# A change to a kernel

A Trainium2 kernel in Tile. Each change is traced through the code before it is run; then its result is given, and at the end why.

## The inputs

From the reference program:

~~~python
kernel_name = 'mk_adj_resnorm_d4_adj_512_239d31'
~~~

The reference program's inputs, by name, type and shape:

~~~text
x: float32 [3327, 512]
adj: int32 [3327, 3327]
L0_gnn_W: float32 [8, 512, 64]
L0_gnn_a1: float32 [8, 64]
L0_gnn_a2: float32 [8, 64]
L1_gnn_W_self: float32 [512, 512]
L1_gnn_b_self: float32 [512]
L1_gnn_W_nb: float32 [512, 512]
L1_gnn_b_nb: float32 [512]
L1_gnn_W_comb: float32 [1024, 512]
L1_gnn_b_comb: float32 [512]
L2_gnn_W_nb: float32 [512, 512]
L2_gnn_b_nb: float32 [512]
L2_gnn_W_line: float32 [512, 512]
L2_gnn_b_line: float32 [512]
L3_gnn_W: float32 [4, 128, 128]
L3_gnn_a: float32 [4, 256]
~~~

## The kernel

This version passes the check below. Parts that the changes do not touch are left out, as marked.

~~~python
from contextlib import ExitStack
import concourse.bass as bass
import concourse.tile as tile
from concourse import mybir
from concourse.masks import make_identity
# ... lines 6 to 11 stand in the diff
U32 = mybir.dt.uint32
I16 = mybir.dt.int16
AF = mybir.ActivationFunctionType
ALU = mybir.AluOpType
AX = mybir.AxisListType
PSUM = bass.MemoryType.PSUM
DRAM = bass.MemoryType.DRAM
P = 128
BIG = 1e30
EPS = 1e-5
GAT_ALPHA = 0.2
SAGE_ALPHA = 0.01
KEEP = 64.0
@with_exitstack
def general_path(
    ctx: ExitStack,
    tc: tile.TileContext,
    x: bass.AP,
    adj: bass.AP,
    l0_w: bass.AP,
    l0_a1: bass.AP,
    l0_a2: bass.AP,
    l1_w_self: bass.AP,
    l1_b_self: bass.AP,
# ... lines 36 to 46 left out
):
    nc = tc.nc
    N, D = x.shape
    NB = (N + P - 1) // P
    NP = NB * P
# ... lines 52 to 55 left out
    const = ctx.enter_context(tc.tile_pool(name="const", bufs=1))
    dram = ctx.enter_context(tc.tile_pool(name="dram", bufs=1, space=DRAM))
# ... lines 58 to 86 left out
    def load_block(t, src, b):
        if src is not x:
# ... lines 89 to 102 left out
    def layernorm_store(fin, y, b, dst):
        st = fin.tile([P, 6], F32, name="st")
        nc.vector.bn_stats(st, y)
        mv = fin.tile([P, 2], F32, name="mv")
        nc.vector.bn_aggr(mv, st)
        rs = fin.tile([P, 1], F32, name="rs")
        nc.gpsimd.tensor_scalar(rs, mv[:, 1:2], EPS, 1.0, ALU.add, ALU.mult)
        nc.gpsimd.tensor_tensor(rs, rs, mhalf, ALU.pow)
        o = fin.tile([P, D], F32, name="o")
        nc.vector.tensor_scalar(o, y, mv[:, 0:1], rs, ALU.subtract, ALU.mult)
        if dst is not out:
# ... lines 114 to 117 left out
    def columns_to_rows(ps, pool, dst, cols, n):
        for c0 in range(0, n, P):
            k = min(P, n - c0)
            pt = ps.tile([P, P], F32, name="pt_rows", tag="tr")
            nc.tensor.transpose(pt[:k, :], cols[:, c0:c0 + k], ident)
            sb = pool.tile([P, P], F32, name="sb_rows")
            nc.vector.tensor_copy(sb[:k, :], pt[:k, :])
            nc.sync.dma_start(dst[c0:c0 + k, :], sb[:k, :])
    def gat(lname, src, dst, H, OUT, load_weights, first):
        FUSED = OUT < P
        M = OUT + 1 if FUSED else OUT
        HM = H * M
        with ExitStack() as lay:
            keep = lay.enter_context(tc.tile_pool(name=lname + "keep", bufs=1))
# ... lines 132 to 137 left out
            if first:
# ... lines 139 to 142 left out
            with tc.tile_pool(name=lname + "pw", bufs=1) as wp, \
                    tc.tile_pool(name=lname + "px", bufs=3) as xp, \
                    tc.tile_pool(name=lname + "pp", bufs=2, space=PSUM) as ps:
# ... lines 146 to 152 left out
                for b in range(NB):
# ... lines 154 to 167 left out
                    if first:
                        wb = xp.tile([P, H, M], F32, name="wb")
                        nc.vector.tensor_copy(wb[:, :, :OUT], pw)
                        if FUSED:
                            nc.gpsimd.memset(wb[:, :, OUT:M], 1.0)
# ... lines 173 to 177 left out
            with ExitStack() as pa:
                one = pa.enter_context(tc.tile_pool(name=lname + "a1", bufs=1))
                two = pa.enter_context(tc.tile_pool(name=lname + "a2", bufs=2))
# ... lines 181 to 184 left out
                for b in range(NB):
                    ab = two.tile([P, NP], I32, name="ab")
                    load_adj(ab, b)
                    mneg = one.tile([P, NP], BF16, name="mneg", bufs=1 if first else 2)
                    if first:
# ... lines 190 to 194 left out
                        near = one.tile([P, NP], BF16, name="near")
                        nc.vector.tensor_scalar(near, cum, KEEP, 2.0, ALU.is_le, ALU.add)
                        code = two.tile([P, NP], BF16, name="code")
                        nc.vector.tensor_mul(code, near, m)
# ... lines 199 to 215 left out
            with tc.tile_pool(name=lname + "s", bufs=2) as sp, \
                    tc.tile_pool(name=lname + "sp", bufs=2, space=PSUM) as ps:
# ... lines 218 to 222 left out
                columns_to_rows(ps, sp, uv_d, uv.rearrange("p h s b -> p (h s b)"), H * 2 * NB)
                if first:
                    cols = sp.tile([P, 3, NB], F32, name="cols")
                    nc.vector.tensor_scalar(cols[:, 0, :], deg, 0.0, None, ALU.is_equal)
# ... lines 227 to 230 left out
                    columns_to_rows(ps, sp, rows_d, cols.rearrange("p s b -> p (s b)"), 3 * NB)
            with ExitStack() as pm:
                one = pm.enter_context(tc.tile_pool(name=lname + "m1", bufs=1))
                two = pm.enter_context(tc.tile_pool(name=lname + "m2", bufs=2))
                tp = pm.enter_context(tc.tile_pool(name=lname + "mt", bufs=4))
                fin = pm.enter_context(tc.tile_pool(name=lname + "mf", bufs=2))
                if first:
# ... lines 238 to 242 left out
                with tc.tile_pool(name=lname + "cp", bufs=1, space=PSUM) as ps:
# ... lines 244 to 251 left out
                G = 512 // M
                for b0, nb in chunks(7):
                    W = nb * P
# ... lines 255 to 260 left out
                    for h in range(H):
# ... lines 262 to 268 left out
                        for j in range(NB):
# ... lines 270 to 276 left out
                            nc.scalar.activation(tw, tw, AF.Exp)
                            for s in range(2):
                                nc.tensor.matmul(acc[:M, s, :hw], wh[:, j, h * M:(h + 1) * M],
# ... lines 280 to 284 left out
                        for s in range(2):
                            nc.tensor.matmul(acc[:M, s, :hw], colsum[:, h * M:(h + 1) * M],
                                             empty[:, s * hw:(s + 1) * hw], start=False, stop=True)
                        ot = two.tile([P, 7 * P], F32, name="ot")
                        nc.scalar.copy(ot[:M, :W].rearrange("p (s i) -> p s i", s=2), acc[:M, :, :hw])
# ... lines 290 to 300 left out
                        for q0 in range(0, nb, G):
                            n = min(G, nb - q0)
                            pt = ps.tile([P, G, M], F32, name="pt", tag="tr")
                            for q in range(n):
                                nc.tensor.transpose(pt[:, q, :], ot[:M, (q0 + q) * P:(q0 + q + 1) * P],
                                                    ident[:M, :M])
                            if FUSED:
                                nc.vector.reciprocal(rden[:, q0:q0 + n], pt[:, :n, OUT:M])
                            nc.vector.tensor_mul(hb[:, q0:q0 + n, h, :], pt[:, :n, :OUT],
                                                 rden[:, q0:q0 + n].to_broadcast([P, n, OUT]))
                    for q in range(nb):
# ... lines 312 to 316 left out
                        nc.scalar.activation(e, e, AF.Exp)
# ... lines 318 to 321 left out
    def aggregate(lname, src, dst, edge, rrow, load_weights, dense):
        with ExitStack() as lay:
            one = lay.enter_context(tc.tile_pool(name=lname + "1", bufs=1))
            two = lay.enter_context(tc.tile_pool(name=lname + "2", bufs=2))
            three = lay.enter_context(tc.tile_pool(name=lname + "3", bufs=3))
            fin = lay.enter_context(tc.tile_pool(name=lname + "f", bufs=2))
            pa = lay.enter_context(tc.tile_pool(name=lname + "pa", bufs=1, space=PSUM))
            ps = lay.enter_context(tc.tile_pool(name=lname + "ps", bufs=2, space=PSUM))
# ... lines 330 to 333 left out
            for b0, nb in chunks(4):
                W = nb * P
# ... lines 336 to 347 left out
                at = two.tile([P, DC, 4 * P], F32, name="at")
                for c in range(DC):
                    nc.vector.tensor_mul(at[:, c, :W], acc[:, c, :W], rr[:, :W])
# ... lines 351 to 356 left out
                dense(one, fin, ps, weights, b0, nb, at, xt, xr, dst)
# ... lines 358 to 367 left out
    def l0_weights(wp, xp):
        H, _, OUT = l0_w.shape
# ... lines 370 to 393 left out
    def l1_dense(one, fin, ps, weights, b0, nb, at, xt, xr, dst):
        ws, wn, wc, bc, bs = weights
        W = nb * P
        comb = one.tile([P, 2 * DC, 4 * P], F32, name="comb")
        for s, (w, v) in enumerate(((ws, xt), (wn, at))):
# ... lines 399 to 424 left out
    def l2_dense(one, fin, ps, weights, b0, nb, at, xt, xr, dst):
        wn, wl, bn, bl = weights
        for q in range(nb):
            z = []
            for name, w, bias, v in (("xj", wn, bn, at), ("xi", wl, bl, xt)):
# ... lines 430 to 436 left out
                z.append(zz)
# ... lines 438 to 442 left out
    def l3_weights(wp, xp):
        H, K, OUT = l3_w.shape
        Q = OUT // 4
        raw = wp.tile([P, H, 4, Q], F32, name="raw")
        nc.sync.dma_start(raw.rearrange("p h s q -> p h (s q)"), l3_w.rearrange("h p o -> p h o"))
        neg = wp.tile([P, H, 4, Q], F32, name="neg")
        nc.vector.tensor_scalar(neg, raw, -1.0, None, ALU.mult)
        w = wp.tile([P, DC, H, OUT], F32, name="w")
        r, i, j, k = range(4)
        table = (((raw, r), (raw, i), (raw, j), (raw, k)),
                 ((neg, i), (raw, r), (raw, k), (neg, j)),
                 ((neg, j), (neg, k), (raw, r), (raw, i)),
                 ((neg, k), (raw, j), (neg, i), (raw, r)))
        for c in range(4):
            for s in range(4):
                part, at = table[c][s]
                nc.vector.tensor_copy(w[:, c, :, s * Q:(s + 1) * Q], part[:, :, at, :])
        a = wp.tile([P, 2, H, OUT], F32, name="a")
        for s in range(2):
            nc.sync.dma_start(a[:, s], bass.AP(tensor=l3_a.tensor, offset=l3_a.offset + s * OUT,
                                               ap=[[0, P], [2 * OUT, H], [1, OUT]]))
        return w, a
    gat("l3", xs_d[2], out, l3_w.shape[0], l3_w.shape[2], l3_weights, False)
HEAVY = ((0, 9, 14, 120, 9, 3), (9, 18, 14, 120, 9, 3), (18, 27, 14, 120, 9, 3))
CAPS = (0, 19, 15, 13, 11, 10, 10, 9, 9, 8, 8, 7, 7, 7, 7, 7, 6, 6, 6, 6, 6, 6, 6, 6, 5, 5)
SLOTS = (0, 48, 40, 40, 32, 32, 32, 32, 32) + (24,) * 17
SEGMENTS = (0, 16, 12, 10, 9, 8, 8, 8, 7, 7, 7, 7, 7, 6, 6, 6, 6, 6, 6, 6, 6, 6, 6, 6, 6, 6)
GROUP = 4
SPAN = 10
LATE = 4
RANGE = 60.0
class EdgeList:
    def __init__(self, pool, name, cuts, L, K, rounds, at):
        self.cuts, self.L, self.K, self.rounds, self.at = cuts, L, K, rounds, at
        self.idx = pool.tile([P, L], U32, name=f"idx{name}")
        self.dst = pool.tile([P, L], BF16, name=f"dst{name}")
        self.near = None
        self.nmid = pool.tile([P, 1], F32, name=f"nmid{name}")
class Banks:
    def __init__(self, rest, **pools):
# ... lines 483 to 488 stand in the diff
    def add(self, stages):
        self.live.append(stages)
    def step(self):
        for stages in list(self.live):
            if next(stages, self) is self:
                self.live.remove(stages)
    def drain(self, between=lambda: None):
        while self.live:
            self.step()
            between()
@with_exitstack
def sparse_path(ctx, tc, flag_i, x, adj, l0_w, l0_a1, l0_a2, l1_w_self, l1_b_self, l1_w_nb, l1_b_nb,
                l1_w_comb, l1_b_comb, l2_w_nb, l2_b_nb, l2_w_line, l2_b_line, l3_w, l3_a, out):
    nc = tc.nc
    N, D = x.shape
    NB = (N + P - 1) // P
    NP = NB * P
    LAST = N - (NB - 1) * P
    DC = D // P
    HW = NP // 2
    assert LAST == P - 1 and NB % 2 == 0
    def row(src, n, rows=P):
        return bass.AP(tensor=src.tensor, offset=src.offset, ap=[[0, rows], [1, n]])
    def pool_in(lay, name, bufs=1, **kw):
        return lay.enter_context(tc.tile_pool(name=name, bufs=bufs, reuse_waits="tile", **kw))
    const = pool_in(ctx, "s_const")
    dram = ctx.enter_context(tc.tile_pool(name="s_dram", bufs=1, space=DRAM))
    keep = pool_in(ctx, "s_keep")
    lists = []
    for b in range(NB):
        parts = HEAVY if b == 0 else ((0, SEGMENTS[b], CAPS[b], SLOTS[b], SEGMENTS[b], 1),)
        total = parts[-1][1]
        lists.append([])
        for q, (s0, s1, L, K, n, rounds) in enumerate(parts):
            cuts = [int(NP * ((s0 + (s1 - s0) * s / n) / total) ** 2) // 2 * 2 for s in range(n + 1)]
            cuts = [c for i, c in enumerate(cuts) if i in (0, n) or c >= 8 * rounds]
            lists[b].append(EdgeList(keep, f"{b}_{q}", cuts, L, K, rounds, sum(map(len, lists)) - 0))
    for l in lists[0]:
        l.near = keep.tile([P, l.L], BF16, name="near" + l.idx.name)
    NL = sum(map(len, lists))
# ... lines 529 to 531 left out
    first = [sum(chunks_of[1:b]) for b in range(NB + 1)]
    cnt = keep.tile([P, NL], F32, name="cnt")
    dgs = keep.tile([P, NL], F32, name="dgs")
# ... lines 535 to 540 left out
    def iota(name, n, dtype, step, base, mult, pool=const):
        t = pool.tile([P, n], dtype, name=name)
# ... lines 543 to 555 left out
    before = const.tile([P, P], F32, name="before")
# ... lines 557 to 567 left out
    H0, _, OUT0 = l0_w.shape
    H3, _, OUT3 = l3_w.shape
    ROWS = N + 2
    t0_d = dram.tile([ROWS, H0 * (OUT0 + 2)], F32, name="t0_d")
    t1_d = dram.tile([ROWS, 3 * D], BF16, name="t1_d")
    x1_d = dram.tile([NP, D], F32, name="x1_d")
    z1_d = dram.tile([NP, D], F32, name="z1_d")
    t2_d = dram.tile([ROWS, 3 * D], BF16, name="t2_d")
    t3_d = dram.tile([ROWS, H3 * (OUT3 + 2)], F32, name="t3_d")
# ... lines 577 to 585 left out
            nc.sync.dma_start(t[p0:p1], src_d[b * P + p0:b * P + p1, :])
    def transposed(pool, ps, src, xsum=None, b=0):
        pt = ps.tile([P, DC, P], F32, name="pt", tag="tr")
        for c in range(DC):
            nc.tensor.transpose(pt[:, c, :], src[:, c * P:(c + 1) * P], ident)
        xt = pool.tile([P, DC, P], F32, name="xt")
        if xsum is None:
            nc.scalar.copy(xt, pt)
            return xt
        n = LAST if b == NB - 1 else P
        for c in range(DC):
            nc.scalar.activation(xt[:, c, :n], pt[:, c, :n], AF.Identity, accum_out=xsum[:, c, b:b + 1])
        if n < P:
            nc.scalar.copy(xt[:, :, n:], pt[:, :, n:])
        return xt
    def times(ps, xt, w):
        po = ps.tile([P, D], F32, name="po")
        for c in range(DC):
            nc.tensor.matmul(po, xt[:, c, :], w[:, c], start=c == 0, stop=c == DC - 1)
        return po
    def moments(fin, y):
        st = fin.tile([P, 6], F32, name="st")
        nc.vector.bn_stats(st, y)
        mv = fin.tile([P, 2], F32, name="mv")
        nc.vector.bn_aggr(mv, st)
        return mv
    def rstd(fin, mv):
        rs = fin.tile([P, 1], F32, name="rs")
        nc.gpsimd.tensor_scalar(rs, mv[:, 1:2], EPS, 1.0, ALU.add, ALU.mult)
        nc.gpsimd.tensor_tensor(rs, rs, mhalf, ALU.pow)
        return rs
    def pieces(t3, t, src=None):
        src = t if src is None else src
        nc.scalar.copy(t3[:, 0], src)
        yield
        nc.vector.tensor_sub(t, src, t3[:, 0])
        yield
        nc.scalar.copy(t3[:, 1], t)
        yield
        nc.vector.tensor_sub(t3[:, 2], t, t3[:, 1])
    def scaled(o, y, mv, rs):
        nc.vector.tensor_scalar(o, y, mv[:, 0:1], rs, ALU.subtract, ALU.mult)
    def structure(big, mid, ps):
        abs_ = [[big.tile([P, HW], I32, name=f"ab{k}{s}") for s in range(2)] for k in range(1)]
        for ab in abs_:
            nc.gpsimd.memset(ab[1][:, HW - 1:], 0)
        def fetch(b):
            ab = abs_[b % len(abs_)]
            for s in range(2):
                w = min(HW, N - s * HW)
                if b == NB - 1:
                    nc.gpsimd.memset(ab[s][96:P, :], 0)
                for p0, p1 in rows_of(b):
                    nc.sync.dma_start(ab[s][p0:p1, :w], adj[b * P + p0:b * P + p1, s * HW:s * HW + w])
            return ab
        def masks(b, ab):
            ms = []
            for s in range(2):
                m = big.tile([P, HW], BF16, name="m", bufs=2)
                nc.scalar.activation(m, ab[s], AF.Sign, accum_out=half[:, s, b:b + 1])
                ms.append(m)
# ... lines 647 to 649 left out
        for b in range(NB):
# ... lines 651 to 655 left out
            if many:
                nc.vector.tensor_add(deg[:, b:b + 1], half[:, 0, b:b + 1], half[:, 1, b:b + 1])
                lone = mid.tile([P, 1], F32, name="lone")
                nc.vector.tensor_scalar(lone, deg[:, b:b + 1], 0.0, None, ALU.is_equal)
            seen = None
            for q, l in enumerate(lists[b]):
                L, K, cuts, rounds, a = l.L, l.K, l.cuts, l.rounds, l.at
                E = 1 if l.near is None else 2
                dg = dgs[:, a:a + 1]
# ... lines 665 to 669 left out
                for s in range(len(cuts) - 1):
# ... lines 671 to 676 left out
                    if s == (len(cuts) - 1) // 2:
                        if q == 0 and ab is not None:
# ... lines 679 to 704 left out
                if l.near is not None:
                    upto = mid.tile([P, 1], F32, name="upto", bufs=2)
                    if seen is None:
# ... lines 708 to 717 left out
                W = K + E + 1
                G = min(SPAN, 512 // W)
                for c0 in range(0, L, G):
                    g = min(G, L - c0)
                    u = mid.tile([P, g * P], BF16, name="u")
                    nc.vector.tensor_scalar(u, place[:, c0 * P:(c0 + g) * P], start, None, ALU.is_ge)
# ... lines 724 to 733 left out
                    off = mid.tile([P, g, 1], I16, name="off")
                    nc.vector.tensor_sub(off[:, :, 0], pos[:, c0:c0 + g], v[:, :, 1])
                    eq = mid.tile([P, g, K], I16, name="eq")
                    nc.vector.tensor_tensor(eq, slot[:, None, :K].to_broadcast([P, g, K]),
                                            off.to_broadcast([P, g, K]), ALU.is_equal)
                    nc.vector.tensor_mul(eq, eq, v[:, :, 1 + E:])
                    with nc.allow_low_precision(reason="whole numbers below 4096"):
                        nc.vector.tensor_reduce(l.idx[:, c0:c0 + g], eq, AX.X, ALU.add)
                    nc.vector.scalar_tensor_tensor(l.dst[:, c0:c0 + g], l.idx[:, c0:c0 + g], 0.0, v[:, :, 0],
                                                   ALU.is_gt, ALU.mult)
                    if l.near is not None:
                        nc.vector.tensor_sub(off[:, :, 0], pos[:, c0:c0 + g], v[:, :, 2])
                        nc.vector.scalar_tensor_tensor(l.near[:, c0:c0 + g], off[:, :, 0], -KEEP,
                                                       l.dst[:, c0:c0 + g], ALU.is_ge, ALU.mult)
            yield b
    def groups():
        for b in range(NB):
            at = 0
            for l in lists[b]:
                n = -(-l.L // GROUP)
                c0 = 0
                for k in range(n):
                    g = l.L // n + (k < l.L % n)
# ... lines 757 to 764 stand in the diff
                in_offset=bass.IndirectOffsetOnAxis(ap=l.idx[:, c0 + c:c0 + c + 1], axis=0))
        return t
# ... lines 767 to 775 stand in the diff
            self.table, self.H, self.OUT, self.w, self.wa, self.k = table, H, OUT, w, wa, k
            self.M = OUT + 2
            self.fall = keep.tile([P, 3 * H, NB], F32, name=name + "fall")
            self.own = keep.tile([P, 3, 2 * H, NB], BF16, name=name + "own")
            self.xsum = keep.tile([P, DC, NB], F32, name=name + "xsum")
        def products(self, ps, xt):
            pw = times(ps, xt, self.w)
            pf = ps.tile([P, 2 * self.H], F32, name="pf")
            for c in range(DC):
                nc.tensor.matmul(pf, xt[:, c, :], self.wa[:, c, :], start=c == 0, stop=c == DC - 1)
            return pw, pf
        def write(self, b, pool, pw, pf):
            H, OUT = self.H, self.OUT
            tb = pool.tile([P, H, self.M], F32, name="tg")
            nc.scalar.copy(tb[:, :, :OUT], pw.rearrange("p (h o) -> p h o", h=H))
            nc.vector.tensor_copy(self.fall[:, :2 * H, b], pf)
            nc.vector.tensor_copy(tb[:, :, OUT], pf[:, H:])
            nc.vector.tensor_scalar(tb[:, :, OUT + 1], pf[:, H:], GAT_ALPHA, None, ALU.mult)
            nc.vector.tensor_scalar(self.fall[:, 2 * H:, b], pf[:, H:], -1.0, None, ALU.mult)
            store(self.table, b, tb.rearrange("p h m -> p (h m)"), 2)
        def finish(self, pool, ps):
            H, OUT = self.H, self.OUT
            mean = pool.tile([1, H, self.M], F32, name="mean")
# ... lines 799 to 811 left out
            nc.vector.tensor_scalar(dg, ident[:2 * H, :2 * H], mc, None, ALU.mult)
            pb = ps.tile([P, 512], F32, name="pb", tag="tr")
            nc.tensor.matmul(pb[:, :2 * H], ones[:2 * H, :], dg, start=True, stop=True)
            bc = pool.tile([P, 2 * H], F32, name="bc")
            nc.vector.tensor_copy(bc, pb[:, :2 * H])
            nc.vector.tensor_copy(mean[:, :, OUT], bc[0:1, :H])
            nc.vector.tensor_scalar(mean[:, :, OUT + 1], bc[0:1, :H], GAT_ALPHA, None, ALU.mult)
            for r in range(2):
                nc.sync.dma_start(self.table[r:r + 1, :], mean.rearrange("p h m -> p (h m)"))
            f1 = self.fall[:, :H, :]
            sh = pool.tile([P, H, NB], F32, name="sh")
            nc.vector.tensor_tensor(sh, f1, bc[:, :H, None].to_broadcast([P, H, NB]), ALU.add)
            nc.vector.scalar_tensor_tensor(sh, sh, GAT_ALPHA, sh, ALU.mult, ALU.max)
            u = self.fall[:, H:2 * H, :]
            v = self.fall[:, 2 * H:, :]
            nc.vector.tensor_sub(u, f1, sh)
            nc.vector.scalar_tensor_tensor(v, f1, GAT_ALPHA, sh, ALU.mult, ALU.subtract)
            for _ in pieces(self.own, self.fall[:, H:, :]):
                pass
            sp = pool.tile([P, H], F32, name="sp")
            nc.vector.tensor_add(sp, bc[:, :H], bc[:, H:])
            mxs = pool.tile([P, 1], F32, name="mxs")
            nc.vector.tensor_reduce(mxs, sp, AX.X, ALU.max)
# ... lines 835 to 872 stand in the diff
                for s in range(2):
                    nc.tensor.matmul(accs[b][s], S[:, c, :], G[:, c, s * hh * M:(s + 1) * hh * M],
                                     start=at + c == 0, stop=at + c == chunks_of[b] - 1)
            if at + g == chunks_of[b]:
                done(b, accs.pop(b))
        def summed(self, fin, acc, xb):
            H, OUT = self.H, self.OUT
            hh = H // 2
            rden = fin.tile([P, 2, hh, 1], F32, name="rden")
            h = fin.tile([P, 2, hh, OUT], F32, name="h")
            for s in range(2):
                nc.vector.tensor_scalar(rden[:, s], acc[s][:, :, OUT:OUT + 1], 1e-30, None, ALU.max)
            nc.vector.reciprocal(rden, rden)
            for s in range(2):
                nc.vector.tensor_mul(h[:, s], acc[s][:, :, :OUT], rden[:, s].to_broadcast([P, hh, OUT]))
            hq = h.rearrange("p s h o -> p (s h o)")
            e = fin.tile([P, D], F32, name="e")
            nc.scalar.activation(e, hq, AF.Exp)
            yield
            nc.vector.scalar_tensor_tensor(hq, hq, 0.0, xb, ALU.max, ALU.add)
            nc.vector.scalar_tensor_tensor(e, e, 1.0, hq, ALU.min, ALU.add)
            mv = moments(fin, e)
            yield
            rs = rstd(fin, mv)
            yield
            return e, mv, rs
    def score_weights(wa, tmp, w, a, H, OUT):
        for c in range(DC):
            for s in range(2):
                pr = tmp.tile([P, H, OUT], F32, name="pr")
                nc.vector.tensor_mul(pr, w[:, c], a[:, s])
                nc.vector.tensor_reduce(wa[:, c, s * H:(s + 1) * H], pr, AX.X, ALU.add)
    wpool = pool_in(ctx, "s_w")
    w3 = wpool.tile([P, DC, H3, OUT3], F32, name="w3")
    wa3 = wpool.tile([P, DC, 2 * H3], F32, name="wa3")
    bias1 = wpool.tile([P, D], F32, name="bias1")
    zero = wpool.tile([1, 3 * D], BF16, name="zero")
    nc.gpsimd.memset(zero, 0.0)
    for r in range(2):
        nc.sync.dma_start(t1_d[r:r + 1, :], zero)
        nc.sync.dma_start(t2_d[r:r + 1, :], zero)
    lay = ExitStack()
    wlay = pool_in(lay, "l1w")
    wx = wlay.tile([P, DC, D], F32, name="wx")
    wn = wlay.tile([P, DC, D], F32, name="wn1")
    big = pool_in(lay, "l0big")
    code = iota("code", NP, U16, 1, 2, 0, big)
    mid = pool_in(lay, "l0mid")
    work = Stages()
    with ExitStack() as pro:
        wp = pool_in(pro, "l0pw")
        xp = pool_in(pro, "l0px", 2)
        ps2 = pool_in(pro, "l0pp2", 2, space=PSUM)
        ps1 = pool_in(pro, "l0pp1", 1, space=PSUM)
# ... lines 927 to 929 left out
        w0 = wp.tile([P, DC, H0, OUT0], F32, name="w0")
        for c in range(DC):
            nc.sync.dma_start(w0[:, c], l0_w[:, c * P:(c + 1) * P, :].rearrange("h p o -> p h o"))
        a0 = wp.tile([P, 2, H0, OUT0], F32, name="a0")
        for s, src in enumerate((l0_a1, l0_a2)):
            nc.sync.dma_start(a0[:, s].rearrange("p h o -> p (h o)"), row(src, H0 * OUT0))
        wa0 = wp.tile([P, DC, 2 * H0], F32, name="wa0")
        g0 = Gat("g0", t0_d, H0, OUT0, w0, wa0, 0)
        next(made)
        score_weights(wa0, xp, w0, a0, H0, OUT0)
# ... lines 940 to 948 left out
        def fused_weights():
# ... lines 950 to 966 left out
            pb = ps.tile([P, D], F32, name="po")
            for k in range(2 * DC):
                bb = wp.tile([P, P], F32, name="bb", bufs=2)
                nc.vector.tensor_copy(bb, bs[:, k].to_broadcast([P, P]))
                nc.tensor.matmul(pb, bb, wc[:, k, :], start=k == 0, stop=k == 2 * DC - 1)
            nc.vector.tensor_add(bias1, pb, bc)
        ready, whole = -1, True
        def more(n=1):
            nonlocal ready, whole
            for k in range(n):
                b = next(made, None)
                whole = b is not None or ready == NB - 1
                ready = ready if b is None else b
        fused = Stages()
        for t in range(NB):
            work.add(projection(t))
            work.step()
            more(2)
            if t == 4:
                fused.add(fused_weights())
            fused.step()
        work.drain(more)
        fused.drain(more)
# ... lines 990 to 996 stand in the diff
    banks.rest, banks.pools = ps, {}
    accs, xin = {}, {}
    def layer0(b, acc):
        work.add(layer0_end(b, acc))
    def layer0_end(b, acc):
        yield
        e, mv, rs = yield from g0.summed(fin, acc, xin.pop(b))
        x1 = fin.tile([P, D], F32, name="x1", bufs=2)
        scaled(x1, e, mv, rs)
        store(x1_d, b, x1)
        xt = transposed(fin, ps, x1)
        yield
        tb = fin.tile([P, D], F32, name="tb", bufs=2)
        t3 = fin.tile([P, 3, D], BF16, name="t3", bufs=2)
        for _ in pieces(t3, tb, times(ps, xt, wn)):
            pass
        store(t1_d, b, t3.rearrange("p s d -> p (s d)"), 2)
        yield
        zb = fin.tile([P, D], F32, name="tb", bufs=2)
        nc.scalar.copy(zb, times(ps, xt, wx))
        store(z1_d, b, zb)
    for item in groups():
        b, at = item[0], item[4]
        while ready < b:
            more()
        if at == 0:
            xin[b] = fin.tile([P, D], F32, name="xb", bufs=3)
            load(xin[b], x, b)
        work.add(g0.group(item, pools, accs, layer0))
        more()
        work.step()
        more()
    assert ready == NB - 1
    work.drain()
    lay.close()
    ctx.enter_context(tc.manual_schedule())
    xpool = pool_in(ctx, "s_x")
    xres = [xpool.tile([P, D], F32, name=f"xres{b}") for b in range(NB)]
    nc.vector.tensor_add(deg, half[:, 0, :], half[:, 1, :])
    nc.vector.tensor_scalar(rdeg, deg, 1.0, None, ALU.max)
# ... lines 1037 to 1045 stand in the diff
        if at == 0:
            accs[b] = pacc.tile([P, D], F32, name="acc")
        for c in range(g):
            for k in range(3):
                nc.tensor.matmul(accs[b], S[:, c, :], G[:, c, k * D:(k + 1) * D],
                                 start=at + c + k == 0, stop=k == 2 and at + c == chunks_of[b] - 1)
        if at + g == chunks_of[b]:
            done(b, accs.pop(b))
    with ExitStack() as lay:
        wp = pool_in(lay, "l2w")
        wn2 = wp.tile([P, DC, D], F32, name="wn2")
        wl2 = wp.tile([P, DC, D], F32, name="wl2")
        bn = wp.tile([P, D], F32, name="bn")
# ... lines 1059 to 1065 stand in the diff
        late = []
        def transposed_weights():
            for src, o in ((l2_w_nb, wn2), (l2_w_line, wl2)):
                for k in range(DC):
                    raw = fin.tile([P, D], F32, name="raw")
                    nc.sync.dma_start(raw, src[k * P:(k + 1) * P, :])
                    yield
                    pt = ps.tile([P, DC, P], F32, name="pt", tag="tr")
                    for c in range(DC):
                        nc.tensor.transpose(pt[:, c, :], raw[:, c * P:(c + 1) * P], ident)
                    nc.scalar.copy(o[:, :, k * P:(k + 1) * P], pt)
        def score_parts():
            Q = OUT3 // 4
            raw3 = wp.tile([P, H3, 4, Q], F32, name="raw3")
            nc.sync.dma_start(raw3.rearrange("p h s q -> p h (s q)"), l3_w.rearrange("h p o -> p h o"))
            a3 = wp.tile([P, 2, H3, OUT3], F32, name="a3")
            for s in range(2):
                nc.sync.dma_start(a3[:, s], bass.AP(tensor=l3_a.tensor, offset=l3_a.offset + s * OUT3,
                                                    ap=[[0, P], [2 * OUT3, H3], [1, OUT3]]))
            yield
            neg3 = wp.tile([P, H3, 4, Q], F32, name="neg3")
            nc.vector.tensor_scalar(neg3, raw3, -1.0, None, ALU.mult)
            r, i, j, k = range(4)
            signs = (((raw3, r), (raw3, i), (raw3, j), (raw3, k)),
                     ((neg3, i), (raw3, r), (raw3, k), (neg3, j)),
                     ((neg3, j), (neg3, k), (raw3, r), (raw3, i)),
                     ((neg3, k), (raw3, j), (neg3, i), (raw3, r)))
            for c in range(4):
                yield
                for s in range(4):
                    part, at = signs[c][s]
                    nc.vector.tensor_copy(w3[:, c, :, s * Q:(s + 1) * Q], part[:, :, at, :])
            yield
            score_weights(wa3, wp, w3, a3, H3, OUT3)
        def layer1(b, acc):
            work.add(layer1_end(b, acc))
        def layer1_end(b, acc):
            yield
            zb = xin.pop(b)
            y = fin.tile([P, D], F32, name="e")
            nc.vector.scalar_tensor_tensor(y, acc, rdeg[:, b:b + 1], zb, ALU.mult, ALU.add)
            nc.vector.tensor_add(y, y, bias1)
            nc.vector.scalar_tensor_tensor(y, y, 0.0, xres[b], ALU.max, ALU.add)
            mv = moments(fin, y)
            yield
            rs = rstd(fin, mv)
            yield
            x2 = xres[b]
            scaled(x2, y, mv, rs)
            yield
            xt = transposed(xts, ps, x2)
            yield
            po = times(ps, xt, wn2)
            yield
            tb = fin.tile([P, D], F32, name="tb")
            nc.vector.tensor_add(tb, po, bn)
            t3 = fin.tile([P, 3, D], BF16, name="t3")
            own = own_part(b, xt)
            if b < NB - LATE:
                work.add(own)
            else:
                late.append(own)
            yield from pieces(t3, tb)
            store(t2_d, b, t3.rearrange("p s d -> p (s d)"), 2)
        def own_part(b, xt):
            yield
            po = times(ps, xt, wl2)
            yield
            xi = fin.tile([P, D], F32, name="xi")
            nc.vector.tensor_add(xi, po, bl)
            nc.vector.scalar_tensor_tensor(xi, xi, SAGE_ALPHA, xi, ALU.mult, ALU.max)
            nc.vector.tensor_add(xres[b], xi, xres[b])
        prep = transposed_weights()
        for k in range(2 * DC + 1):
            next(prep, None)
        work.add(score_parts())
        for item in groups():
            b, at = item[0], item[4]
            if at == 0:
# ... lines 1145 to 1151 stand in the diff
            if late and len(late) + len(work.live) < LATE + 2:
                work.add(late.pop(0))
# ... lines 1154 to 1162 stand in the diff
        ps = Banks(ps1, po=ps2)
        g3 = Gat("g3", t3_d, H3, OUT3, w3, wa3, 1)
        def layer2(b, acc):
            work.add(layer2_end(b, acc))
        def layer2_end(b, acc):
            yield
            y = fin.tile([P, D], F32, name="e")
            nc.scalar.mul(y, acc, rnear if b == 0 else rdeg[:, b:b + 1])
            yield
            nc.vector.scalar_tensor_tensor(y, y, SAGE_ALPHA, y, ALU.mult, ALU.max)
            nc.vector.tensor_add(y, y, xres[b])
            mv = moments(fin, y)
            yield
            rs = rstd(fin, mv)
            yield
            scaled(xres[b], y, mv, rs)
            yield
            xt = transposed(fin, ps, xres[b], g3.xsum, b)
            yield
            pw, pf = g3.products(ps, xt)
# ... lines 1183 to 1194 stand in the diff
            work.add(layer3_end(b, acc))
        def layer3_end(b, acc):
            yield
            e, mv, rs = yield from g3.summed(fin, acc, xres[b])
            o = fin.tile([P, D], F32, name="o")
            nm = fin.tile([P, 1], F32, name="nm")
            nc.vector.scalar_tensor_tensor(nm, mv[:, 0:1], -1.0, rs, ALU.mult, ALU.mult)
            nc.scalar.activation(o, e, AF.Identity, bias=nm, scale=rs)
            store(out, b, o)
        def verdict():
            yield
            bad = fin.tile([P, 2, NL], F32, name="bad")
            nc.vector.memset(bad, 0.0)
            n0 = len(HEAVY)
            found = fin.tile([P, NB], F32, name="found")
            nc.vector.tensor_copy(found[:, 1:], cnt[:, n0:])
            nc.vector.tensor_reduce(found[:, 0:1], cnt[:, :n0], AX.X, ALU.add)
            nc.vector.tensor_tensor(bad[:, 0, :NB], deg, found, ALU.not_equal)
            nc.vector.tensor_add(bad[:, 1, :], starts, dgs)
            room = fin.tile([P, NL], F32, name="room")
            for ls in lists:
                for l in ls:
                    nc.gpsimd.memset(room[:, l.at:l.at + 1], float(l.L * P))
# ... lines 1218 to 1224 left out
            pt = pools[3].tile([P, GROUP, 2, H3], F32, name="pe")
            nc.tensor.matmul(pt[0:1, 0, 0, 0:1], tot[:, 0:1], ones[:, 0:1], start=True, stop=True)
            nc.vector.tensor_copy(flag_i, pt[0:1, 0, 0, 0:1])
        work.add(verdict())
        for item in groups():
            work.add(g3.group(item, pools, accs, layer3, sall))
            work.step()
        work.drain()
@with_exitstack
def kernel_body(ctx: ExitStack, tc: tile.TileContext, *args):
    nc = tc.nc
    pool = ctx.enter_context(tc.tile_pool(name="flagp", bufs=1))
# ... lines 1237 to 1245 left out
def kernel(**inputs):
# ... lines 1247 to 1249 left out
    from concourse import mybir as _mybir
    from concourse.bass_utils import run_bass_kernel_spmd as _run
    nc = _bacc.Bacc("TRN2", target_bir_lowering=False, num_devices=1)
    arrays, args = {}, []
    for name in _INS:
        a = _np.ascontiguousarray(inputs[name])
        arrays[f"in_{name}_dram"] = a
        args.append(nc.dram_tensor(f"in_{name}_dram", a.shape, _mybir.dt.from_np(a.dtype), kind="ExternalInput").ap())
    for i, (shape, dtype) in enumerate(_OUTS):
        dt = _mybir.dt.from_np(_np.dtype(dtype))
        args.append(nc.dram_tensor(f"out_{i}_dram", shape, dt, kind="ExternalOutput").ap())
# ... lines 1261 to 1265 left out
~~~

## The check

Each version is built for the chip and then run in the instruction-level simulator with its race detector on. The run must end, and the outputs must be finite and agree with the reference within bounds. A version can fail by a data race, a semaphore race, a deadlock, NaN or inf, wrong values, a read of memory that it has not written, or a refusal by the build. The simulator fills memory that was never written with NaN and refuses most reads of bytes that still belong to an earlier tile. Tile gives a tile its slot at its first write; tiles of one tag take their slots in the order in which the code first writes them, while other ready work may be reordered; a deadlock over slots is found when the kernel is built.

## Change 1, to the kernel above

~~~diff
--- before.py
+++ after.py
@@ -6,6 +6,7 @@
 from concourse._compat import with_exitstack
 F32 = mybir.dt.float32
 BF16 = mybir.dt.bfloat16
+FP8 = mybir.dt.float8e4
 I32 = mybir.dt.int32
 I8 = mybir.dt.int8
 U16 = mybir.dt.uint16
@@ -483,6 +484,14 @@
         self.rest, self.pools = rest, pools
     def tile(self, *args, **kw):
         return self.pools.get(kw.get("tag", kw["name"]), self.rest).tile(*args, **kw)
+class Ring:
+    def __init__(self, pool, n, width, dtype):
+        self.n, self.at = n, 0
+        self.t = pool.tile([P, n, width], dtype, name="gt")
+    def take(self, g):
+        at = self.at if self.at + g <= self.n else 0
+        self.at = at + g
+        return self.t[:, at:at + g, :]
 class Stages:
     def __init__(self):
         self.live = []
@@ -757,8 +766,8 @@
                     yield b, l, c0, g, at
                     c0 += g
                     at += g
-    def gather(pool, table, l, c0, g, width, dtype=F32):
-        t = pool.tile([P, GROUP, width], dtype, name="gt")
+    def gather(ring, table, l, c0, g):
+        t = ring.take(g)
         for c in range(g):
             nc.gpsimd.indirect_dma_start(
                 out=t[:, c, :], out_offset=None, in_=table[:, :],
@@ -767,9 +776,10 @@
     def kept(sall, b, at, g):
         return None if sall is None or b == 0 else sall[:, first[b] + at:first[b] + at + g, :]
     def select(pool, which, c0, g, dtype=F32, s=None):
+        kw = {} if s is None else dict(saturate=False)
         s = pool.tile([P, GROUP, P], dtype, name="sel") if s is None else s
         nc.vector.tensor_tensor(s[:, :g, :], lane1[:, None, :].to_broadcast([P, g, P]),
-                                which[:, c0:c0 + g, None].to_broadcast([P, g, P]), ALU.is_equal)
+                                which[:, c0:c0 + g, None].to_broadcast([P, g, P]), ALU.is_equal, **kw)
         return s
     class Gat:
         def __init__(self, name, table, H, OUT, w, wa, k):
@@ -835,38 +845,40 @@
             nc.vector.tensor_scalar(spread[:, self.k:self.k + 1], mxs, RANGE, None, ALU.is_gt)
         def group(self, item, pools, accs, done, sall=None):
             b, l, c0, g, at = item
-            gp, sp, pacc, pone = pools
+            ring, sp, pacc, pone = pools
             H, OUT, M = self.H, self.OUT, self.M
             hh = H // 2
-            G = gather(gp, self.table, l, c0, g, H * M)
+            G = gather(ring, self.table, l, c0, g)
             far = sp.tile([P, GROUP * P], I16, name="far")
             nc.scalar.activation(far[:, :g * P], place[:, c0 * P:(c0 + g) * P], AF.Abs, bias=l.nmid, scale=2.0)
             yield
             have = kept(sall, b, at, g)
+            ds = sp.tile([P, GROUP * P], BF16, name="ds")
+            nc.vector.tensor_scalar(ds[:, :g * P], far[:, :g * P], dgs[:, l.at:l.at + 1], None, ALU.is_lt)
+            yield
+            pe = pone.tile([P, GROUP, 2, H], F32, name="pe")
+            for c in range(g):
+                for k in range(3):
+                    nc.tensor.matmul(pe[:, c], ds[:, c * P:(c + 1) * P], self.own[:, k, :, b],
+                                     start=k == 0, stop=k == 2)
+            yield
+            sc = sp.tile([P, GROUP, 2, H], F32, name="sc")
+            Gh = G.rearrange("p c (h m) -> p c h m", m=M)
+            nc.vector.tensor_tensor(sc[:, :g], pe[:, :g], Gh[:, :, :, OUT:].rearrange("p c h s -> p c s h"), ALU.add)
+            nc.vector.tensor_tensor(sc[:, :g, 0], sc[:, :g, 0], sc[:, :g, 1], ALU.max)
+            w = pone.tile([P, GROUP, H], F32, name="w")
+            nc.scalar.activation(w[:, :g], sc[:, :g, 0], AF.Exp)
+            nc.scalar.activation(Gh[:, :, :, OUT], sc[:, :g, 0], AF.Exp)
             if have is None:
                 S = select(sp, l.dst, c0, g)
             else:
                 S = sp.tile([P, GROUP, P], F32, name="sel")
                 nc.scalar.copy(S[:, :g], have)
-            ds = sp.tile([P, GROUP * P], BF16, name="ds")
-            nc.vector.tensor_scalar(ds[:, :g * P], far[:, :g * P], dgs[:, l.at:l.at + 1], None, ALU.is_lt)
-            pe = pone.tile([P, GROUP, 2, H], F32, name="pe")
-            for c in range(g):
-                for k in range(3):
-                    nc.tensor.matmul(pe[:, c], ds[:, c * P:(c + 1) * P], self.own[:, k, :, b],
-                                     start=k == 0, stop=k == 2)
-            yield
-            sc = sp.tile([P, GROUP, 2, H], F32, name="sc")
-            Gh = G[:, :g, :].rearrange("p c (h m) -> p c h m", m=M)
-            nc.vector.tensor_tensor(sc[:, :g], pe[:, :g], Gh[:, :, :, OUT:].rearrange("p c h s -> p c s h"), ALU.add)
-            nc.vector.tensor_tensor(sc[:, :g, 0], sc[:, :g, 0], sc[:, :g, 1], ALU.max)
-            w = pone.tile([P, GROUP, H], F32, name="w")
-            nc.scalar.activation(w[:, :g], sc[:, :g, 0], AF.Exp)
-            nc.scalar.activation(Gh[:, :, :, OUT], sc[:, :g, 0], AF.Exp)
-            yield
-            Gc = G[:, :g, :].rearrange("p c (h m) -> p (c h) m", m=M)
+            yield
+            Gc = G.rearrange("p c (h m) -> p (c h) m", m=M)
             nc.vector.tensor_mul(Gc[:, :, :OUT], Gc[:, :, :OUT],
                                  w[:, :g].rearrange("p c (h o) -> p (c h) o", o=1).to_broadcast([P, g * H, OUT]))
+            yield
             if at == 0:
                 accs[b] = [pacc.tile([P, hh, M], F32, name="acc") for s in range(2)]
             for c in range(g):
@@ -990,7 +1002,7 @@
         g0.finish(xp, ps)
         while not whole:
             more()
-    pools = (pool_in(lay, "l0g", 5), pool_in(lay, "l0s", 2),
+    pools = (Ring(pool_in(lay, "l0g"), 20, H0 * (OUT0 + 2), F32), pool_in(lay, "l0s", 2),
              pool_in(lay, "l0pa", 4, space=PSUM), pool_in(lay, "l0p1", 1, space=PSUM))
     fin = pool_in(lay, "l0f")
     ps = pools[3]
@@ -1037,9 +1049,10 @@
     nc.vector.tensor_scalar(rnear, rdeg[:, 0:1], KEEP, None, ALU.min)
     nc.vector.reciprocal(rdeg, rdeg)
     nc.vector.reciprocal(rnear, rnear)
-    def mean_group(item, table, near, gp, sp, pacc, accs, done, sall=None):
+    def mean_group(item, table, near, ring, sp, pacc, accs, done, sall=None):
         b, l, c0, g, at = item
-        G = gather(gp, table, l, c0, g, 3 * D, BF16)
+        G = gather(ring, table, l, c0, g)
+        yield
         yield
         S = select(sp, l.near if near and l.near is not None else l.dst, c0, g, BF16, kept(sall, b, at, g))
         yield
@@ -1059,7 +1072,7 @@
         nc.sync.dma_start(bn, row(l2_b_nb, D))
         bl = wp.tile([P, D], F32, name="bl")
         nc.sync.dma_start(bl, row(l2_b_line, D))
-        gp, sp = pool_in(lay, "l1g", 4), pool_in(lay, "l1s", 3)
+        ring, sp = Ring(pool_in(lay, "l1g"), 16, 3 * D, BF16), pool_in(lay, "l1s", 3)
         fin = pool_in(lay, "l1f", 2)
         pacc, ps = pool_in(lay, "l1pa", 2, space=PSUM), pool_in(lay, "l1ps", 2, space=PSUM)
         xts = pool_in(lay, "l1xt", LATE + 2)
@@ -1145,7 +1158,7 @@
                 load(xres[b], x1_d, b)
                 xin[b] = fin.tile([P, D], F32, name="zb", bufs=3)
                 load(xin[b], z1_d, b)
-            work.add(mean_group(item, t1_d, False, gp, sp, pacc, accs, layer1))
+            work.add(mean_group(item, t1_d, False, ring, sp, pacc, accs, layer1))
             work.step()
         while work.live:
             work.step()
@@ -1154,9 +1167,9 @@
         for own in late:
             work.add(own)
         work.drain()
-    sall = pool_in(ctx, "s_all").tile([P, first[NB], P], BF16, name="sall")
+    sall = pool_in(ctx, "s_all").tile([P, first[NB], P], FP8, name="sall")
     with ExitStack() as lay:
-        gp, sp = pool_in(lay, "l2g", 4), pool_in(lay, "l2s", 3)
+        ring, sp = Ring(pool_in(lay, "l2g"), 20, 3 * D, BF16), pool_in(lay, "l2s", 3)
         fin = pool_in(lay, "l2f", 2)
         pacc, ps2 = pool_in(lay, "l2pa", 2, space=PSUM), pool_in(lay, "l2p2", 2, space=PSUM)
         ps1 = pool_in(lay, "l2p1", 1, space=PSUM)
@@ -1183,12 +1196,12 @@
             yield
             g3.write(b, fin, pw, pf)
         for item in groups():
-            work.add(mean_group(item, t2_d, True, gp, sp, pacc, accs, layer2, sall))
+            work.add(mean_group(item, t2_d, True, ring, sp, pacc, accs, layer2, sall))
             work.step()
         work.drain()
         g3.finish(fin, ps)
     with ExitStack() as lay:
-        pools = (pool_in(lay, "l3g", 5), pool_in(lay, "l3s", 3),
+        pools = (Ring(pool_in(lay, "l3g"), 28, H3 * (OUT3 + 2), F32), pool_in(lay, "l3s", 3),
                  pool_in(lay, "l3pa", 4, space=PSUM), pool_in(lay, "l3p1", 2, space=PSUM))
         fin = pool_in(lay, "l3f", 2)
         def layer3(b, acc):
~~~

### Trace

1. The diff, hunk by hunk.
 - `FP8 = mybir.dt.float8e4` is a new dtype name.
 - `class Ring` is one SBUF tile `gt` of `[P, n, width]`; `take(g)` hands out `g` consecutive slots and wraps to 0 when they do not fit.
 - `gather` takes a ring instead of a pool tile.
 - `select` passes `saturate=False` when `s` is given.
 - `Gat.group` is cut into other stages, and `sel` moves after the scores.
 - The layer-0 pool becomes `Ring(pool_in(lay, "l0g"), 20, ...)`.
 - `mean_group` uses the ring and gains a `yield`.
 - Layer 1 gets a ring of 16, layer 2 a ring of 20, layer 3 a ring of 28.
 - `sall` becomes FP8.

2. What orders a ring's reuse? Before, every group had its own `gt` tile. Now all groups share one tile that is never released between them. Tile orders overlapping accesses in the order the code traces them. If a later gather is traced before an earlier group's last read of a slot, that read lawfully sees the new bytes. So the trace order must be counted.

3. Stages of `group`, from its yields:
 - stage 0: gather and `far`
 - stage 1: `ds`
 - stage 2: `pe` matmuls
 - stage 3: `sc`, `w`, Exp into `Gh[:, :, :, OUT]`, `S`
 - stage 4: `nc.vector.tensor_mul(Gc[:, :, :OUT], ...)`
 - stage 5: `nc.tensor.matmul(accs[b][s], S[:, c, :], G[:, c, ...])`

 `step` runs `for stages in list(self.live)`, oldest first, one stage each. The layer-0 loop adds one group and calls `work.step()` once per item. Group i therefore gathers in step i and does its last read in step i+5, ahead of group i+5's gather. When group i gathers, the four groups before it still need their slots. Five groups of at most 4 make 20, which equals the ring size, but only if no slots are wasted at a wrap.

4. Group sizes: `n = -(-l.L // GROUP)`, `g = l.L // n + (k < l.L % n)`. Each HEAVY list has L = 14, so n = 4 and the sizes are 4, 4, 3, 3, three times over. Block 1 has L = 19, n = 5, sizes 4, 4, 4, 4, 3.

5. The ring of 20 by hand, as [start, end):
 - groups 1 to 5: [0,4) [4,8) [8,11) [11,14) [14,18)
 - group 6: 18+4 = 22 > 20, so [0,4); live groups 2 to 5 begin at 4, clear
 - group 7: [4,7); group 3 at 8 is clear
 - group 8: [7,10); group 4 at 11 is clear
 - group 9: [10,14); group 5 at 14 is clear
 - group 10: [14,18); clear
 - group 11: 18+3 = 21 > 20, so [0,3); group 7 at 4 is clear
 - group 12: [3,6); group 8 at 7 is clear
 - group 13 (block 1): [6,10); group 9 at 10 is clear
 - group 14: [10,14); group 15: [14,18); clear
 - group 16: 18+4 = 22, so [0,4); live groups are 12 to 15, and group 12 holds [3,6)

 Slot 3 is in both.

6. Does group 12 still need slot 3 then? Group 12 gathers in step 12, does `ds` in 13, `pe` in 14, `sc` and Exp in 15, the `Gc` multiply in 16, and its matmul in 17. Group 16's gather is traced at the end of step 16, after that multiply. In step 17 the matmul for c = 0 reads slot 3, which now holds group 16's fourth gathered row set, unscaled. The gather is ordered after the multiply and before the matmul, so no race exists: the order is definite and wrong.

7. Does it matter numerically? Group 12 is columns 11 to 13 of the third list of block 0. `S` selects by group 12's own `dst`, so block 0's accumulator gets block 1's neighbours' raw rows in place of exp-weighted ones. Column OUT, the softmax denominator, receives the table's raw score `pf[:, H:]` in place of an Exp value. A slot without an edge has `dst` 0, since `l.dst` comes from `is_gt` times a value, and presumably matches no lane. Whether column 11 of 14 holds edges depends on the data, but CAPS of 19 for block 1 against 42 columns for block 0 suggests lists cut close to their fill. Up to 128 edges are affected. The values are finite gathered floats; the `1e-30` max on the denominator could yield huge but finite numbers, which normalization then limits. The error passes on through `x1_d`, the later layers and the column sums.

8. Other rings. `mean_group` has gather, an empty stage, `select`, then matmul: four stages, so three groups of at most 4 are live, 12 in all. A wrap happens only at an end of at least 13 in the ring of 16 and at least 17 in that of 20, so no overlap. Layer 3 has six stages and 20 live slots, but wraps only at an end of at least 25 of 28. Both close; layer 0's wrap at 18 against 19 live-and-new slots does not.

9. The moved tiles. `pe` and `w` with one buffer in layer 0: group i reads `pe` in stage 3, run before group i+1's stage 2 in the same step; `w` likewise in stage 4. `sel` with two buffers is written in stage 3 and read in stage 5; group i+2 writes it after group i's matmul in that step. No slot cycle appears.

10. FP8 `sall`. It stores 0 or 1, exact in that format. Its rows are written by `select` in layer 2 and read in layer 3 by `nc.scalar.copy`, with b = 0 excluded on both sides by `kept`. The stationary operand becomes fp8 beside a bf16 `G`; the Trainium skill does not say that two operand dtypes must agree. `saturate` is a builder keyword whose meaning is not printed. Space: `first[NB]` is 205, so `sall` falls from 52,480 to 26,240 bytes per partition, which covers the ring growth in layers 2 and 3; layers 0 and 1 keep 20 and 16 slots.

11. Weighing. The slot-3 overlap between groups 12 and 16 in layer 0 is fixed by trace order and holds on every schedule. It gives ordered, finite, wrong sums for block 0. A build refusal over the fp8 operands or `saturate` would come earlier but has no printed support. The forecast is wrong values.

Verdict before the run: it gives wrong values (chance of passing: 9 in 100).

### Result

The version produced NaN or inf.

~~~text
NonfiniteError: dt.float32@h_3404_set:[[512, 128], [1, 512]]_acted has 2264 nonfinite elements, 3.45458984375%
~~~

## Trying a fix

Steps 5 and 6 found it: in the ring of 20, group 16 gathers over slot 3 before group 12's matmul. Raw scores in the denominator can drive it down to the 1e-30 floor; `h` then grows huge and the Exp over its 512 columns overflows, likely the 2264 elements. One stage fewer cures it.

~~~diff
--- before.py
+++ after.py
@@ -879,5 +879,4 @@
             nc.vector.tensor_mul(Gc[:, :, :OUT], Gc[:, :, :OUT],
                                  w[:, :g].rearrange("p c (h o) -> p (c h) o", o=1).to_broadcast([P, g * H, OUT]))
-            yield
             if at == 0:
                 accs[b] = [pacc.tile([P, hh, M], F32, name="acc") for s in range(2)]
~~~

Group i now ends in step i+4, before group i+4 gathers, so three older groups are live. A wrap starts at an end of at least 17, so they begin at 5 or later, clear of [0,4); later takes stay clear too. The ring of 28 has more room. No memory is added. `sel` and `w` are read one step sooner, which adds no slot cycle. The fp8 `sall` in layers 2 and 3 stays the main risk, perhaps hidden until now. Chance of passing: 82 in 100.

The patched version passed the check.

The run confirms that one stage fewer ends the fault under the check; the patched version was not run on a chip. The patch cures the overlap, and gives up the stage between multiply and matmul, in layer 3 too, whose ring of 28 did not need it. The forecast's "`sel` and `w` are read one step sooner" is false for `w`: its multiply stays in stage 4. `take` still checks nothing.

## Why change 1 failed

A slice of a ring may be handed out again only after its last reader has been traced. Tile takes dependencies from trace order and keeps it, so an early reuse is ordered and wrong, not a race. In layer 0 the first kernel gave each group its own `gt` tile from a pool of 5, released after its last reader. By the code a chip would compute the same wrong sums; not run.

The trace in hindsight. Steps 4 to 6 found the overlap; step 7 misjudged its symptom. It said the clamp "could yield huge but finite numbers, which normalization then limits". It did not follow those numbers to `nc.scalar.activation(e, hq, AF.Exp)`, which comes before `moments` and before the `ALU.min` with 1.0, so a large positive `h` is inf there. Step 7 had already noted that raw scores enter the denominator; that they can be negative completes the argument.

Step 11 repeats "finite" and names block 0 alone, though group 17 at [4,7) also takes slot 6 from block 1's group 13 at [6,10), whose matmul is traced in step 18. The patched version traces that matmul in step 17, ahead of group 17's gather.

Step 8 holds, with the new group in its counts. In layer 1 a gather finds only two earlier groups unread, so at a wrap with an end of 13 or more they start at 5 or later. Its layer-3 count of "20 live slots" includes the new group; four live groups are 16. The risks of step 10, the fp8 `sall` and `saturate`, did not show in the passing run.

To carry over. When per-group tiles become slices of one hand-managed ring, count the slots lost at a wrap against the groups still unread in trace order. Then carry a corrupted denominator through every later Exp before choosing between finite and inf.
